# A change to a kernel

A Trainium2 kernel in raw Bass. Each change is traced through the code before it is run; then its result is given, and at the end why.

## The inputs

From the reference program:

~~~python
kernel_name = 'mk_xattn_ffn_d2_seqx_r8_4cdc60'
~~~

The reference program's inputs, by name, type and shape:

~~~text
x: float32 [2, 512, 128]
ctx_1024: float32 [2, 77, 128]
mask_Bx1x1xS2_if1: int32 [2, 1, 1, 77]
L0_xattn_Wq: float32 [128, 128]
L0_xattn_bq: float32 [128]
L0_xattn_Wk: float32 [128, 128]
L0_xattn_bk: float32 [128]
L0_xattn_Wv: float32 [128, 128]
L0_xattn_bv: float32 [128]
L0_xattn_Wo: float32 [128, 128]
L0_xattn_bo: float32 [128]
L0_ffn_rW1: float32 [64, 128]
L0_ffn_rb1: float32 [64]
L0_ffn_ln_g: float32 [64]
L0_ffn_ln_b: float32 [64]
L0_ffn_rW2: float32 [8, 64]
L0_ffn_rb2: float32 [8]
L0_ffn_qW: float32 [8, 128, 128]
L0_ffn_qb: float32 [8, 128]
L0_ffn_kW: float32 [8, 128, 128]
L0_ffn_kb: float32 [8, 128]
L0_ffn_vW: float32 [8, 128, 128]
L0_ffn_vb: float32 [8, 128]
L0_ffn_oW: float32 [8, 128, 128]
L0_ffn_ob: float32 [8, 128]
L1_xattn_W: float32 [128, 128]
L1_xattn_b: float32 [128]
L1_ffn_Wqkv: float32 [6, 128, 3072]
L1_ffn_q_scale: float32 [6, 64]
L1_ffn_k_scale: float32 [6, 64]
L1_ffn_Wo: float32 [6, 1024, 128]
L1_ffn_ln_g: float32 [6, 128]
L1_ffn_ln_b: float32 [6, 128]
L1_ffn_W1: float32 [6, 128, 682]
L1_ffn_b1: float32 [6, 682]
L1_ffn_W2: float32 [6, 341, 128]
L1_ffn_b2: float32 [6, 128]
~~~

## The kernel

This version passes the check below. Parts that the changes do not touch are left out, as marked.

~~~python
from contextlib import ExitStack
import concourse.bass as bass
from concourse import mybir
F32 = mybir.dt.float32
BF16 = mybir.dt.bfloat16
I32 = mybir.dt.int32
ALU = mybir.AluOpType
ACT = mybir.ActivationFunctionType
AX = mybir.AxisListType
B, S, E, SC = 2, 512, 128, 77
NT = B * S // 128
TB = S // 128
H, DH = 16, 8
HG = 4
NE, RH = 8, 64
DEPTH, HL, DL, W = 6, 16, 64, 32
INNER = HL * DL
HP = HL // 2
FI = 341
FC = ((0, 128), (128, 128), (256, 85))
# ... lines 21 to 24 left out
class Memory:
    def __init__(self, nc, ctx):
        self.nc, self.ctx = nc, ctx
# ... lines 28 to 39 left out
        self.PM = self.ps("PM", [128, 2, 512])
        self.PV = self.ps("PV", [128, 512])
        self.PX = self.ps("PX", [128, 512])
    def within(self, ctx):
        self.ctx = ctx
        return self
    def sb(self, name, shape, dt=F32):
        return self.ctx.enter_context(self.nc.sbuf_tensor(name, shape, dt))
    def ps(self, name, shape):
        return self.ctx.enter_context(self.nc.psum_tensor(name, shape, F32))
    def sem(self, name):
        return self.ctx.enter_context(self.nc.semaphore(name))
class Chain:
    def __init__(self, eng, sem):
        self.eng, self.sem, self.n = eng, sem, 0
# ... lines 55 to 62 left out
class Event:
    def __init__(self, sem, per, credit=0):
        self.sem, self.per, self.credit = sem, per, credit
    def at(self, layer, idx):
        return layer * self.per + (idx + 1 + self.credit)
class Norm:
    def __init__(self, m, name, src, dst, transposed=True):
        self.m, self.src, self.dst, self.transposed = m, src, dst, transposed
# ... lines 71 to 104 left out
def stage_a(nc, shared, d):
    with ExitStack() as ctx:
        m = shared.within(ctx)
        X, XNT, CTX, CTXT, PA, PM, PV, PX = m.X, m.XNT, m.CTX, m.CTXT, m.PA, m.PM, m.PV, m.PX
        WQ, WK, WV = (m.sb(n, [128, HG * 128]) for n in ("WQ", "WK", "WV"))
        WO = m.sb("WO", [128, HG, E])
        BQ, BK = m.sb("BQ", [128, HG]), m.sb("BK", [128, HG])
# ... lines 112 to 114 left out
        QT, V = m.sb("QT", [128, B, HG, S]), m.sb("V", [SC, B, HG * 128])
        KT = m.sb("KT", [128, B, HG, 4, SC])
        P = m.sb("P", [128, 2, H, SC])
# ... lines 118 to 128 left out
        mixed, mixed_out = m.sem("a_mixed"), m.sem("a_mixed_out")
        projected, added = m.sem("a_projected"), m.sem("a_added")
        NPROJ = 2 * HG + 1
        with nc.Block() as block:
# ... lines 133 to 204 left out
            def _(act):
# ... lines 206 to 212 left out
                for b in range(B):
                    for i in range(NPROJ):
                        k = b * NPROJ + i
                        act.wait_ge(prod, k + 1)
                        if i == NPROJ - 1:
                            ins = nc.scalar.activation(V[:, b, :], PA[0:SC, k % 4, :], ACT.Copy)
                        elif i % 2 == 0:
                            ins = nc.scalar.activation(QT[:, b, i // 2, :], PA[:, k % 4, :], ACT.Identity, bias=BQ[:, i // 2:i // 2 + 1])
                        else:
                            for j in range(4):
                                r = slice(32 * j, 32 * j + 32)
                                ins = nc.scalar.activation(KT[r, b, i // 2, j, :], PA[r, k % 4, 0:SC], ACT.Identity, bias=BK[r, i // 2:i // 2 + 1])
# ... lines 225 to 276 left out
def stage_b_router(nc, shared, d, GATE):
    with ExitStack() as ctx:
        m = shared.within(ctx)
        X, XNT, PA, PM, PV, PX = m.X, m.XNT, m.PA, m.PM, m.PV, m.PX
# ... lines 281 to 396 left out
KQ = TERMS * DH
# ... lines 398 to 419 left out
    before = len(EARLY) if first else len(EARLY) - 3 + e * USES
# ... lines 421 to 423 left out
def stage_b_experts(nc, shared, d, GATE):
    with ExitStack() as ctx:
        m = shared.within(ctx)
        X, XNT, PA, PM, PV, PX = m.X, m.XNT, m.PA, m.PM, m.PV, m.PX
# ... lines 428 to 447 left out
        filled, drained = m.sem("e_filled"), m.sem("e_drained")
# ... lines 449 to 453 left out
        mixed, mixed_out = m.sem("e_mixed"), m.sem("e_mixed_out")
# ... lines 455 to 457 left out
        with nc.Block() as block:
            @block.sync
            def _(sp):
# ... lines 461 to 465 left out
                def take_out(e, b):
                    k = e * B + b
                    for i in range(2):
                        sp.wait_ge(parted, k * 2 + (i + 1))
                        for part, (at, n) in enumerate(RUNS):
                            for r in range(2):
                                x = PARTS[64 * r:64 * r + 64, i]
                                src = x[:, part:part + 1, :].broadcast_to([64, n, S]) if i == 0 else x[:, 0:n, :]
# ... lines 474 to 480 left out
                def slot(e, g, first, last):
# ... lines 482 to 490 left out
                    if g == 2 and not last:
                        sp.wait_ge(filled, use(e, 1, "v"))
                        load(VW, "vWT", e + 1, v_in)
                    if g == 1 and not first:
                        sp.wait_ge(filled, use(e, 0, "o"))
# ... lines 496 to 500 left out
                sp.wait_ge(keys_set, 1)
# ... lines 502 to 510 left out
            def _(pool):
                gp = nc.gpsimd
                def split(e, b, first_use):
                    for i in range(2):
                        k = (e * B + b) * 2 + i
                        pool.wait_ge(drained, first_use + i)
                        if not (isinstance(k, int) and k < 2):
                            pool.wait_ge(parked, (e * B + b) * PARK)
                        pool.sem_inc(pool_passed, 1)
# ... lines 520 to 524 left out
                        pool.sem_inc(pool_passed, 1)
# ... lines 526 to 528 left out
                def split_maxima(e, g):
                    k, x = e * NG + g, NM[:, g % 2]
                    pool.wait_ge(maxed, k * 16 + 16)
                    pool.sem_inc(pool_passed, 1)
# ... lines 533 to 536 left out
                    pool.sem_inc(pool_passed, 1)
# ... lines 538 to 560 left out
            def _(pe):
                def scratch(n):
                    if not (isinstance(n, int) and n == 1):
                        pe.wait_ge(drained, n - 1)
                def proj(e, b, what, n):
# ... lines 566 to 569 left out
                    pe.matmul(PX[:, :], lhsT=w[:, 0:E], rhs=XNT[:, b * S:(b + 1) * S], start=True, stop=True).then_inc(filled, 1)
                def values(e, b, n):
# ... lines 572 to 577 left out
                    mm.then_inc(filled, 1)
                def turn4(src, n):
# ... lines 580 to 583 left out
                    mm.then_inc(filled, 1)
# ... lines 585 to 587 left out
                def out_proj(e, n, b):
# ... lines 589 to 594 left out
                    mm.then_inc(filled, 1)
                def query_major(e, g, s, rs=(0, 1)):
                    t, hp, b = s // 2, 2 * (g % HG) + 1 - s % 2, g // HG
                    if g % HG == 0 and s == 0 and 0 in rs:
                        pe.wait_ge(spread, (e * B + b) * SPREAD + SPREAD)
                    for r in rs:
# ... lines 601 to 603 left out
                        pe.matmul(PM[:, r, :], lhsT=QX[64 * r:64 * r + KQ, b, hp, t * 128:(t + 1) * 128],
                                  rhs=KX[64 * r:64 * r + KQ, b, hp, :], start=True, stop=True).then_inc(qscored, 1)
                def key_major(e, g, s):
                    f = (e * NG + g) * 8 + s
                    kt, pair, b = s // 2, s % 2, g // HG
                    hp = 2 * (g % HG) + pair
# ... lines 610 to 617 left out
                def mix(e, g, kt):
# ... lines 619 to 625 left out
                    mm.then_inc(mixed, 1)
# ... lines 627 to 683 left out
            def _(act):
                s_ = nc.scalar
                def exps(e, g, s):
                    kt, pair, k = s // 2, s % 2, (e * NG + g) * 4
                    act.wait_ge(kscored, (e * NG + g) * 8 + (s + 1))
                    if not (isinstance(k, int) and k + kt < 4):
                        act.wait_ge(mixed, k + (kt - 3))
                    s_.activation(PT[:, kt, pair * 2 * S:(pair + 1) * 2 * S], PA[:, 2 * pair:2 * pair + 2, :].rearrange("p a b -> p (a b)"),
                                  ACT.Exp, scale=SCALE).then_inc(exped, 1)
                def proj_out(e, b, what, n):
                    k = (e * B + b) * 2
                    act.wait_ge(filled, n)
# ... lines 696 to 698 left out
                    s_.activation(Q32[:, i, :], PX[:, :], ACT.Identity, bias=bias[:, :]).then_inc(drained, 1)
                def values_out(b, n):
                    act.wait_ge(filled, n)
                    s_.activation(VP[:, b, :, :, 0:DH], PX[:, :].rearrange("p (t h d) -> p t h d", t=TB, h=H), ACT.Copy).then_inc(drained, 1)
                def rows_out(e, g, n):
                    k = e * NG + g
                    act.wait_ge(filled, n)
                    if not (isinstance(k, int) and k < 2):
                        act.wait_ge(rows_in, (k - 1) * 64)
                    s_.activation(ROWS[:, g % 2, :], PX[0:12, :], ACT.Copy).then_inc(drained, 1)
                def rows_sent(g, n):
                    act.wait_ge(drained, n)
                    for j in range(4):
                        at = 64 * (j % 2) + KQ
                        act.dma_start(QX[at:at + 3, g // HG, 2 * (g % HG) + j // 2, :], ROWS[3 * j:3 * j + 3, g % 2, :]).then_inc(rows_in, 16)
                def mix_out(k, g):
                    act.wait_ge(mixed, 4 * k + 4)
                    s_.activation(AVS[:, g % 2, :], PV[:, :], ACT.Copy).then_inc(mixed_out, 1)
                def ont_out(n):
                    act.wait_ge(filled, n)
                    s_.activation(ONT[:, :], PX[:, :], ACT.Copy).then_inc(drained, 1)
# ... lines 720 to 752 left out
            def _(dve):
                v = nc.vector
                def maxima(e, g, s):
                    t, pair = s // 2, 1 - s % 2
                    for r in range(2):
                        j = 2 * pair + r
                        dve.wait_ge(qscored, (e * NG + g) * 16 + (2 * s + r + 1))
                        v.tensor_reduce(NM[:, g % 2, t, j, 0:1], PM[:, r, :], AX.X, ALU.max, negate=True).then_inc(maxed, 1)
                def normalise(e, g, n, k):
                    b, hg = g // HG, g % HG
                    dve.wait_ge(filled, n)
# ... lines 764 to 769 left out
                    v.tensor_tensor(ON[:, b, :, hg * 32:(hg + 1) * 32].rearrange("p t (j d) -> p t j d", j=4), av[:, :, :, 0:DH],
                                    bc(RSG[:, :, :], 3, [128, TB, 4, DH]), ALU.mult).then_inc(drained, 1)
                def add_out(b, n):
                    dve.wait_ge(filled, n)
                    x = X[:, b * TB:(b + 1) * TB, :]
                    v.tensor_tensor(x, x, PX[:, :].rearrange("p (t e) -> p t e", t=TB), ALU.add).then_inc(drained, 1)
                def slot(e, g, first, last):
# ... lines 777 to 779 left out
                    for s in range(8):
# ... lines 781 to 783 left out
                        elif not (last and g >= NG - 2):
# ... lines 785 to 803 left out
def stage_c(nc, shared, d, V):
    with ExitStack() as ctx:
        m = shared.within(ctx)
        X, XNT, CTX, CTXT, PA, PM, PX = m.X, m.XNT, m.CTX, m.CTXT, m.PA, m.PM, m.PX
        WT, BIAS = m.sb("CW", [128, E]), m.sb("CBIAS", [128, E])
        P, PT, CO = m.sb("CP", [128, NT, SC]), m.sb("CPT", [SC, NT * 128]), m.sb("CO", [128, NT * 128])
        MAX, SUM, REC = m.sb("CMAX", [128, NT]), m.sb("CSUM", [128, NT]), m.sb("CREC", [128, NT])
        norm = Norm(m, "c_norm", X, m.XN)
        names = "loaded scored shifted exped weighted turned turned_out mixed mixed_out projected step"
        q = {x: m.sem("c_" + x) for x in names.split()}
        with nc.Block() as block:
# ... lines 815 to 821 stand in the diff
                sp.dma_start(BIAS[:, :], d["c_b"].partition_broadcast(128)).then_inc(q["loaded"], 16)
            @block.tensor
            def _(pe):
                norm.tensor(pe)
                for b in range(B):
                    pe.wait_ge(norm.done, b + 1)
                    for t in range(TB):
                        n = b * TB + t
                        mm = pe.matmul(PA[:, b, t * 128:t * 128 + SC], lhsT=XNT[:, n * 128:(n + 1) * 128], rhs=CTXT[:, b * SC:(b + 1) * SC],
# ... lines 831 to 833 left out
                for n in range(NT):
                    mm = turn(m, pe, PM[0:SC, n // TB, (n % TB) * 128:(n % TB + 1) * 128], P[:, n, :])
                mm.then_inc(q["turned"], 1)
                pe.wait_ge(q["turned_out"], 1)
                for b in range(B):
                    mm = pe.matmul(PA[:, 2 + b, :], lhsT=CTX[:, b, :], rhs=PT[:, b * S:(b + 1) * S], start=True, stop=True)
                mm.then_inc(q["mixed"], 1)
                pe.wait_ge(q["mixed_out"], 1)
                pe.wait_ge(q["loaded"], 32)
                for n in range(NT):
                    mm = pe.matmul(PM[:, n // TB, (n % TB) * 128:(n % TB + 1) * 128], lhsT=CO[:, n * 128:(n + 1) * 128], rhs=WT[:, :],
# ... lines 845 to 847 left out
            def _(act):
# ... lines 849 to 853 left out
                s.activation(PT[:, :].rearrange("p (b q) -> p b q", b=B), PM[0:SC, :, :], ACT.Copy).then_inc(q["turned_out"], 1)
                act.wait_ge(q["mixed"], 1)
                s.activation(CO[:, :].rearrange("p (b q) -> p b q", b=B), PA[:, 2:4, :], ACT.Copy).then_inc(q["mixed_out"], 1)
            @block.vector
            def _(dve):
# ... lines 859 to 863 left out
                dve.wait_ge(q["scored"], 1)
                chain.link(v.tensor_reduce(MAX[:, :], sc, AX.X, ALU.max))
                v.tensor_tensor(P[:, :, :], sc, bc(MAX[:, :], 2, wide), ALU.subtract).then_inc(q["shifted"], 1)
                dve.wait_ge(q["exped"], 1)
                chain.link(v.tensor_reduce(SUM[:, :], P[:, :, :], AX.X, ALU.add))
                chain.link(v.reciprocal(REC[:, :], SUM[:, :]))
                v.tensor_tensor(P[:, :, :], P[:, :, :], bc(REC[:, :], 2, wide), ALU.mult).then_inc(q["weighted"], 1)
                dve.wait_ge(q["projected"], 1)
# ... lines 872 to 885 stand in the diff
            at = 10 * (c + 1)
            if k <= NT:
                order.append((k, at, "proj", (k, c)))
            if c == 0 and 0 <= o < NT:
                order.append((k, at + -1, "pturn", o))
            if c == 1 and 0 <= s < NT:
                order.append((k, at + 1, "exp", s))
            if c == 2 and 0 <= s < NT:
                order.append((k, at + 3, "weigh", s))
            if c in (1, 2) and 0 <= o < NT:
                order.append((k, at + 4, ("mix", "oturn")[c - 1], o))
            if c == 3 and 0 <= o < NT:
                order.append((k, at + 5, "out", o))
# ... lines 899 to 906 stand in the diff
class Bank:
    def __init__(self, filled, drained, uses):
        self.filled, self.drained = filled, drained
        self.first, self.body, self.last = ([(back, u) for back, name, n in order for u in uses(name, n)] for order in (FIRST, BODY, LAST))
    def number(self, layer, use_):
        back = int((1, use_) in self.body)
        body = layer + back
        if isinstance(body, int) and body == 0:
            return self.first.index((back, use_)) + 1
        before = (body - 1) * len(self.body) + len(self.first)
        if isinstance(body, int) and body == DEPTH:
            return before + (self.last.index((back, use_)) + 1)
        return before + (self.body.index((back, use_)) + 1)
def stage_d(nc, shared, d, V, out):
    with ExitStack() as ctx:
        m = shared.within(ctx)
        X, Y, PA, PM, PV, PX = m.X, m.Y, m.PA, m.PM, m.PV, m.PX
        WQKV, WO = m.sb("DWQKV", [128, 3 * INNER]), m.sb("DWO", [128, HP, E])
# ... lines 925 to 927 left out
        SCL, ROT = m.sb("DSCL", [128, 4, DL]), m.sb("DROT", [128, 4, TB, DL])
        TAB = m.sb("DTAB", [128, 4, TB, DL])
        MASK = m.sb("DMASK", [128, 2, DL])
        HALF = m.sb("DHALF", [128, 8])
        XS = m.sb("DXS", [128, B, W + S])
        RAW, SQ = m.sb("DRAW", [128, 2, 512]), m.sb("DSQ", [128, 2, 512])
        R1, R2, QR = m.sb("DR1", [128, 2, 512]), m.sb("DR2", [128, 2, 512]), m.sb("DQR", [128, 4, 512])
        SS, RN = m.sb("DSS", [128, 2, 8]), m.sb("DRN", [128, 2, 8])
        QT = m.sb("DQT", [128, 2, HP, 128])
# ... lines 937 to 942 stand in the diff
        norm = Norm(m, "d_norm", X, Y, transposed=False)
        step, padded, const = m.sem("d_step"), m.sem("d_padded"), m.sem("d_const")
# ... lines 945 to 950 stand in the diff
        tables = ev("tables", 1)
        def bank(name, uses):
# ... lines 953 to 959 stand in the diff
        joined, rooted = ev("joined", 4 * NT), ev("rooted", 4 * NT)
        roped = ev("roped", 4 * NT, 2)
        turned, turned_out = ev("turned", 4 * NT, 4), ev("turned_out", 4 * NT, 1)
        scored, masked, maxed = ev("scored", NT), ev("masked", NT, 1), ev("maxed", NT)
        shifted, exped, wsum, wrec = (ev(x, NT) for x in ("shifted", "exped", "wsum", "wrec"))
        pturned, pturned_out, mixed, weighted = (ev(x, 2 * NT) for x in ("pturned", "pturned_out", "mixed", "weighted"))
        oturned, ot_out = ev("oturned", 2 * NT, 4), ev("ot_out", 2 * NT, 2)
        added = ev("added", NT)
        xs = bank("xs", lambda name, n: [(name, n)] if name in ("shift", "f1a") else [])
        xl_made, xlt_out = ev("xl_made", B), ev("xlt_out", B)
        stat, aggr, lifted, fstd = ev("stat", B), ev("aggr", B), ev("lifted", B), ev("fstd", B)
        y_half, y_done = ev("y_half", B), ev("y_done", B, B)
        with nc.Block() as block:
            @block.sync
            def _(sp):
                def early(i):
                    sp.dma_start(WQKV[:, :], d["WqkvR"][i].rearrange("o p n -> (o p) n")).then_inc(w_in, 16)
                    sp.dma_start(SCL[:, :, :], d["scales"][i].broadcast_to([128, 4, DL])).then_inc(s_in, 16)
                flat = lambda x: x.rearrange("o p n -> (o p) n")
                def output(i):
                    sp.dma_start(WO[:, :, :].rearrange("p h e -> p (h e)"), flat(d["WoR"][i])).then_inc(o_in, 16)
                def late(i):
                    for dst, src in ((W1[:, :], flat(d["W1"][i])), (W2[:, :, :].rearrange("p c e -> p (c e)"), flat(d["W2R"][i])),
                                     (COLS[:, :], flat(d["cols"][i])), (B2[:, :], d["b2R"][i].broadcast_to([128, E]))):
# ... lines 984 to 1001 stand in the diff
            @block.gpsimd
            def _(pool):
                g = nc.gpsimd
                g.memset(HALF[:, :], -0.5).then_inc(padded, 1)
                g.memset(XS[:, :, :], 0.0).then_inc(padded, 1)
                g.memset(KT[:, :, :, 0:W], 0.0).then_inc(padded, 1)
                pool.wait_ge(padded, 3)
                pool.wait_ge(const, 32)
                pool.sem_inc(roped.sem, roped.credit)
                def piece(layer, name, n):
                    if name == "shift" and n == 0:
                        pool.wait_ge(s_in, layer * 16 + 16)
                        pool.wait_ge(rotated.sem, rotated.at(layer, -1))
                        pool.sem_inc(pool_passed, 1)
                        for i in range(4):
                            ins = g.tensor_tensor(TAB[:, i, :, :], ROT[:, i, :, :], bc(SCL[:, i, :], 1, [128, TB, DL]), ALU.mult)
                        ins.then_inc(tables.sem, 1)
                    elif name == "proj" and n[0] < NT:
                        k = 4 * n[0] + n[1]
                        r1, r2, rn = (x[:, k % 2, :] for x in (R1, R2, RN))
                        qr = QR[:, k % 4, :]
                        pool.wait_ge(rotated.sem, rotated.at(layer, k))
                        pool.wait_ge(turned.sem, turned.at(layer, k - 4))
                        g.tensor_tensor(qr, r1, r2, ALU.add).then_inc(joined.sem, 1)
                        pool.wait_ge(floored.sem, floored.at(layer, k))
                        g.tensor_tensor(rn, rn, HALF[:, 0:8], ALU.pow).then_inc(rooted.sem, 1)
                        pool.wait_ge(joined.sem, joined.at(layer, k))
                        pool.wait_ge(rooted.sem, rooted.at(layer, k))
                        g.tensor_tensor(qr.rearrange("p (h e) -> p h e", h=8), qr.rearrange("p (h e) -> p h e", h=8),
                                        bc(rn, 2, [128, 8, DL]), ALU.mult).then_inc(roped.sem, 1)
                    elif name == "f1b":
                        pool.wait_ge(lifted.sem, lifted.at(layer, n))
                        g.tensor_tensor(m.RSTD[:, 0:TB], m.STD[:, 0:TB], HALF[:, 0:TB], ALU.pow).then_inc(fstd.sem, 1)
                for back, name, n in FIRST:
                    piece(0, name, n)
                with pool.Fori(1, DEPTH) as layer:
                    for back, name, n in BODY:
                        piece(layer - back, name, n)
                for back, name, n in LAST:
                    piece(DEPTH - back, name, n)
            @block.tensor
            def _(pe):
                for e in (turned, oturned):
                    pe.sem_inc(e.sem, e.credit)
                pe.wait_ge(padded, 3)
                def piece(layer, name, n):
                    def wait(e, idx):
                        pe.wait_ge(e.sem, e.at(layer, idx))
                    def free(bank_, use_):
                        number = bank_.number(layer, use_)
                        if not (isinstance(number, int) and number == 1):
                            pe.wait_ge(bank_.drained, number - 1)
                    def proj(n, c):
                        b, t = divmod(n, TB)
                        wv = WQKV[:, 2 * INNER:].rearrange("p (h r e) -> p r h e", r=2, e=DL)
                        k = 4 * n + c
                        if n < NT:
                            if t == 0 and c == 0:
                                pe.wait_ge(xs.drained, xs.number(layer, ("shift", b)))
                            if k == 0:
                                pe.wait_ge(w_in, layer * 16 + 16)
                            free(pm0, ("qk", k))
                            pe.matmul(PM[:, 0, :], lhsT=XS[:, b, W + t * 128:W + (t + 1) * 128], rhs=WQKV[:, c * 512:(c + 1) * 512],
                                      start=True, stop=True).then_inc(pm0.filled, 1)
                        if n:
                            wait(roped, k - 4)
                            wait(turned_out, k - 5)
# ... lines 1069 to 1081 stand in the diff
                        wait(masked, n - 1)
                        pe.sem_inc(pe_passed, 1)
                        for hp in range(HP):
                            for w in range(4):
                                for par in range(2):
                                    r = slice(64 * par, 64 * par + 64)
                                    mm = pe.matmul(PA[32 * w:32 * w + 32, par, hp * DL:(hp + 1) * DL],
                                                   lhsT=QT[r, n % 2, hp, w * W:(w + 1) * W],
                                                   rhs=KT[r, b, hp, t * 128 + w * W:t * 128 + (w + 2) * W], start=True, stop=True)
                        mm.then_inc(scored.sem, 1)
                    def pturn(n):
                        wait(exped, n)
                        for q in range(2):
                            wait(ot_out, 2 * (n - 1) + q)
                            for i in range(4):
                                hp = 4 * q + i
                                src = P[:, n % 2, 2 * hp:2 * hp + 2, :].rearrange("p h k -> p (h k)")
                                mm = turn(m, pe, PA[:, 2 + q, i * 128:(i + 1) * 128], src)
# ... lines 1100 to 1111 stand in the diff
                        for q in range(2):
                            wait(weighted, 2 * n + q)
                            for i in range(4):
                                hp = 4 * q + i
                                src = P[:, n % 2, 2 * hp:2 * hp + 2, :].rearrange("p h k -> p (h k)")
                                mm = turn(m, pe, PA[:, 2 + q, i * 128:(i + 1) * 128], src)
                            mm.then_inc(oturned.sem, 1)
                    def out_proj(n):
# ... lines 1120 to 1122 left out
                        free(pv, ("out", n))
                        for hp in range(HP):
                            mm = pe.matmul(PV[:, 0:E], lhsT=OT[:, hp, :], rhs=WO[:, hp, :], start=hp == 0, stop=hp == HP - 1)
                        mm.then_inc(pv.filled, 1)
                    def turn_batch(what, b, src):
                        free(pv, (what, b))
                        for t in range(TB):
                            mm = turn(m, pe, PV[:, t * 128:(t + 1) * 128], src(t))
                        mm.then_inc(pv.filled, 1)
                    if name == "shift":
                        wait(y_done, n - B)
                        turn_batch(name, n, lambda t: Y[:, n * TB + t, :])
                    elif name == "proj":
                        proj(*n)
                    elif name == "score":
                        score(n)
                    elif name == "pturn":
                        pturn(n)
                    elif name == "mix":
# ... lines 1142 to 1149 left out
                    elif name == "f1b":
                        pe.wait_ge(xs.drained, xs.number(layer, ("f1a", n)))
# ... lines 1152 to 1155 left out
                    elif name == "f3":
                        c = n % 3
                        at, k = FC[c]
# ... lines 1159 to 1162 left out
                        pe.matmul(PM[0:k, 0, :], lhsT=W1[:, FI + at:FI + at + k], rhs=XLT[:, :], start=True, stop=True).then_inc(pm0.filled, 1)
                        free(pm1, ("a", n))
                        pe.matmul(PM[0:k, 1, :], lhsT=W1[:, at:at + k], rhs=XLT[:, :], start=True, stop=True).then_inc(pm1.filled, 1)
                    elif name == "f4":
                        pe.wait_ge(pm1.drained, pm1.number(layer, ("a", 3 * n + 2)))
# ... lines 1168 to 1172 left out
                        mm.then_inc(pv.filled, 1)
# ... lines 1174 to 1181 left out
            def _(act):
                s = nc.scalar
                norm.scalar(act)
                for e in (turned_out, ot_out):
                    act.sem_inc(e.sem, e.credit)
                act.wait_ge(padded, 3)
                def piece(layer, name, n):
                    def wait(e, idx):
                        act.wait_ge(e.sem, e.at(layer, idx))
                    def drained(bank_, use_):
                        act.wait_ge(bank_.drained, bank_.number(layer, use_))
                    def shift(b):
                        act.wait_ge(pv.filled, pv.number(layer, (name, b)))
                        s.activation(XS[0:64, b, W:W + S], PV[0:64, :], ACT.Copy).then_inc(xs.filled, 1)
                        s.activation(XS[64:128, b, W + 1:W + S], PV[64:128, 0:S - 1], ACT.Copy).then_inc(pv.drained, 1)
                        drained(pv, (name, b))
                        s.sem_inc(xs.drained, 1)
                    if name == "shift":
                        shift(n)
                    elif name == "proj":
                        n, c = n
                        k = 4 * n + c
                        if n < NT:
                            act.wait_ge(pm0.filled, pm0.number(layer, ("qk", k)))
                            wait(rotated, k - 2)
                            s.activation(RAW[:, k % 2, :], PM[:, 0, :], ACT.Copy).then_inc(pm0.drained, 1)
                        if n:
                            wait(turned, k - 4)
                            hp, nb, tb = (c % 2) * 4, (n - 1) // TB, (n - 1) % TB
                            dst = QT[:, (n - 1) % 2, hp:hp + 4, :] if c < 2 else KT[:, nb, hp:hp + 4, W + tb * 128:W + (tb + 1) * 128]
                            s.activation(dst, PX[:, :].rearrange("p (h q) -> p h q", h=4), ACT.Copy).then_inc(turned_out.sem, 1)
                        if n < NT:
# ... lines 1214 to 1224 stand in the diff
                    elif name == "pturn":
                        for q in range(2):
                            wait(pturned, 2 * n + q)
                            s.activation(PT[:, 4 * q:4 * q + 4, :], PA[:, 2 + q, :].rearrange("p (h q) -> p h q", h=4), ACT.Copy).then_inc(pturned_out.sem, 1)
                    elif name == "oturn":
                        for q in range(2):
                            wait(oturned, 2 * n + q)
                            s.activation(OT[:, 4 * q:4 * q + 4, :], PA[:, 2 + q, :].rearrange("p (h q) -> p h q", h=4), ACT.Copy).then_inc(ot_out.sem, 1)
                    elif name == "f1a":
                        shift(n)
                    elif name == "f2":
                        act.wait_ge(r_in, layer * 64 + 64)
                        act.wait_ge(pv.filled, pv.number(layer, (name, n)))
                        s.activation(XLT[:, :], PV[:, :], ACT.Identity, bias=COLS[:, 1:2], scale=COLS[:, 0:1]).then_inc(pv.drained, 1)
                        drained(pv, (name, n))
                        s.sem_inc(xlt_out.sem, 1)
                    elif name == "f3":
                        k = FC[n % 3][1]
                        act.wait_ge(pm0.filled, pm0.number(layer, ("gate", n)))
                        if n >= 2:
                            drained(pm1, ("a", n - 2))
                        s.activation(GE[0:k, n % 2, :], PM[0:k, 0, :], ACT.Gelu, bias=COLS[0:k, 5 + n % 3:6 + n % 3]).then_inc(pm0.drained, 1)
                for back, name, n in FIRST:
                    piece(0, name, n)
                with act.Fori(1, DEPTH) as layer:
                    for back, name, n in BODY:
                        piece(layer - back, name, n)
                for back, name, n in LAST:
                    piece(DEPTH - back, name, n)
            @block.vector
            def _(dve):
# ... lines 1256 to 1260 left out
                for e in (summed, rotated, masked, y_done):
                    dve.sem_inc(e.sem, e.credit)
                def piece(layer, name, n):
                    def wait(e, idx):
                        dve.wait_ge(e.sem, e.at(layer, idx))
                    def stands(bank_, use_):
                        dve.wait_ge(bank_.filled, bank_.number(layer, use_))
                    def drained(bank_, use_):
                        dve.wait_ge(bank_.drained, bank_.number(layer, use_))
                    if name == "proj" and n[0] < NT:
# ... lines 1271 to 1275 left out
                        if k == 0:
                            wait(tables, 0)
                        dve.wait_ge(pm0.drained, pm0.number(layer, ("qk", k)))
                        wait(roped, k - 2)
                        v.tensor_tensor(r1, x, bc(tab[:, 0], 1, [128, 8, DL]), ALU.mult).then_inc(step, 1)
# ... lines 1281 to 1286 left out
                    elif name == "score":
# ... lines 1288 to 1290 left out
                        v.tensor_tensor(p.rearrange("p (h r) k -> p r h k", r=2), PA[:, 0:2, :].rearrange("p r (h k) -> p r h k", h=HP),
                                        bc(bc(MASK[:, int(t > 0), :], 1, [128, HP, DL]), 1, [128, 2, HP, DL]), ALU.add).then_inc(masked.sem, 1)
# ... lines 1293 to 1295 left out
                        v.tensor_tensor(p, p, bc(MAX[:, n % 2, :], 2, [128, HL, DL]), ALU.subtract).then_inc(shifted.sem, 1)
# ... lines 1297 to 1301 left out
                    elif name == "mix":
                        wait(wrec, n)
                        for q in range(2):
                            h = slice(8 * q, 8 * q + 8)
                            wait(mixed, 2 * n + q)
                            v.tensor_tensor(P[:, n % 2, h, :], PA[:, 2 + q, :].rearrange("p (h e) -> p h e", h=8),
                                            bc(REC[:, n % 2, h], 2, [128, 8, DL]), ALU.mult).then_inc(weighted.sem, 1)
                    elif name == "out":
                        stands(pv, (name, n))
                        v.tensor_tensor(Y[:, n, :], Y[:, n, :], PV[:, 0:E], ALU.add).then_inc(pv.drained, 1)
                        drained(pv, (name, n))
                        dve.sem_inc(added.sem, 1)
                    elif name == "f1b":
                        stands(pv, (name, n))
                        for t in range(TB):
                            ins = v.bn_stats(m.ST[:, t, :], PV[:, t * 128:(t + 1) * 128])
                        ins.then_inc(stat.sem, 1)
                        wait(stat, n)
                        dve.sem_inc(dve_passed, 1)
                        for t in range(TB):
                            ins = v.bn_aggr(m.MV[:, t, :], m.ST[:, t, :])
                        ins.then_inc(aggr.sem, 1)
# ... lines 1324 to 1326 left out
                        for t in range(TB):
                            ins = v.tensor_scalar(XL[:, t, :], PV[:, t * 128:(t + 1) * 128], m.MV[:, t, 0:1], m.RSTD[:, t:t + 1],
                                                  ALU.subtract, ALU.mult)
                        ins.then_inc(pv.drained, 1)
                        drained(pv, (name, n))
                        dve.sem_inc(xl_made.sem, 1)
                    elif name == "f3":
# ... lines 1334 to 1336 left out
                        stands(pm1, ("a", n))
                        drained(pm0, ("gate", n))
                        v.scalar_tensor_tensor(U[0:k, c, :], PM[0:k, 1, :], COLS[0:k, 2 + c:3 + c], GE[0:k, n % 2, :],
                                               ALU.add, ALU.mult).then_inc(pm1.drained, 1)
                    elif name == "f4":
# ... lines 1342 to 1344 left out
                        stands(pv, (name, n))
                        v.tensor_tensor(y, y, PV[:, :].rearrange("p (t e) -> p t e", t=TB), ALU.add).then_inc(pv.drained, 1)
                        drained(pv, (name, n))
                        dve.sem_inc(y_done.sem, 1)
                for back, name, n in FIRST:
                    piece(0, name, n)
                with dve.Fori(1, DEPTH) as layer:
                    for back, name, n in BODY:
                        piece(layer - back, name, n)
                for back, name, n in LAST:
                    piece(DEPTH - back, name, n)
                for n in range(NT):
                    v.tensor_tensor(m.XN[:, n, :], X[:, n, :], Y[:, n, :], ALU.add).then_inc(finished, 1)
def build(nc, d, out):
    with ExitStack() as ctx:
        shared = Memory(nc, ctx)
        GATE = shared.sb("GATE", [128, NT, NE])
# ... lines 1362 to 1368 stand in the diff
    f = np.float32
    half = np.arange(0, DL, 2, dtype=f)
    inv_freq = (f(1.0) / f(10000.0) ** (half / f(DL))).astype(f)
    pos = np.arange(S, dtype=f)
    freqs = pos[:, None] * inv_freq[None, :]
    freqs = np.concatenate([freqs, freqs], -1)
    base = ((half + f(0.4 * DL)) / f(1.4 * DL)).astype(f)
    power = ((pos - S // 2) / (W // 2)).astype(f)
    scale = base[None, :] ** power[:, None]
    scale = np.concatenate([scale, scale], -1)
    sign = np.where(np.arange(DL) < DL // 2, -1, 1).astype(f)
    cos, sin = np.cos(freqs), np.sin(freqs) * sign
    rot = np.stack([cos * scale, sin * scale, cos / scale, sin / scale]).astype(f)
    rot = rot.reshape(4, TB, 128, DL).transpose(2, 0, 1, 3)
    i, j = np.arange(W)[:, None], np.arange(2 * W)[None, :]
    seen = (j - W <= i) & (j >= i)
# ... lines 1385 to 1387 left out
    first[0:W, 0:W] = NEG
# ... lines 1389 to 1433 left out
    for i, (at, k) in enumerate(FC):
# ... lines 1435 to 1447 left out
~~~

## The check

Each version is built for the chip and then run in the instruction-level simulator with its race detector on. The run must end, and the outputs must be finite and agree with the reference within bounds. A version can fail by a data race, a semaphore race, a deadlock, NaN or inf, wrong values, a read of memory that it has not written, or a refusal by the build. The simulator fills memory that was never written with NaN and refuses most reads of bytes that still belong to an earlier tile.

## Change 1, to the kernel above

~~~diff
--- before.py
+++ after.py
@@ -815,7 +815,7 @@
             @block.gpsimd
             def _(pool):
                 for par in range(2):
-                    nc.gpsimd.memset(V[64 * par:64 * par + 64, :, :, :, 1 - par, :], 0.0)
+                    nc.gpsimd.memset(V[64 * par:64 * par + 64, :, :, 1 - par, :, :], 0.0)
             @block.sync
             def _(sp):
                 sp.dma_start(WT[:, :], d["c_WT"]).then_inc(q["loaded"], 16)
@@ -872,14 +872,19 @@
                 chain.link(v.tensor_tensor(X[:, :, :], X[:, :, :], PM[:, :, :].rearrange("p b (t e) -> p (b t) e", t=TB), ALU.add))
                 dve.wait_ge(q["loaded"], 32)
                 chain.link(v.tensor_tensor(X[:, :, :], X[:, :, :], bc(BIAS[:, :], 1, [128, NT, E]), ALU.add))
+PERIOD = NT + 1
 def layer_order():
     forward = {(0, 0): [("f1a", None)], (0, 1): [("f1b", None)], (1, 0): [("f2", None)],
                (1, 1): [("f3", 0)], (1, 2): [("f3", 1), ("f3", 2)], (1, 3): [("f4", None)]}
     order = []
     for k in range(NT + 5):
         s, o = k - 2, k - 3
+        if k == PERIOD:
+            order.append((k, -5, "early", None))
         if 0 <= s < NT:
             order.append((k, 0, "score", s))
+        if 1 <= k <= NT:
+            order.append((k, 5, "vin", k - 1))
         if k in (0, TB):
             order.append((k, 1, "shift", k // TB))
         for c in range(4):
@@ -899,8 +904,13 @@
             for b in range(B):
                 for name, x in forward.get((k - TB * (b + 1) - 3, c), []):
                     order.append((k, at + (1 if name in ("f1a", "f2") else 6), name, b if x is None else 3 * b + x))
+        if k < NT:
+            order.append((k, 48, "vout", k))
+        if k == NT + 2:
+            order.append((k, 49, "output", None))
+        if k == NT + 4:
+            order.append((k, 49, "late", None))
     return order
-PERIOD = NT + 1
 FIRST = [(0, name, n) for k, at, name, n in layer_order() if k < PERIOD]
 LAST = [(1, name, n) for k, at, name, n in layer_order() if k >= PERIOD]
 BODY = [(k // PERIOD, name, n) for k, at, name, n in sorted(layer_order(), key=lambda x: (x[0] % PERIOD, x[1], -x[0]))]
@@ -937,6 +947,8 @@
         KT = m.sb("DKT", [128, B, HP, W + S])
         P = m.sb("DP", [128, 2, HL, DL])
         MAX, SUM, REC = (m.sb(n, [128, 2, HL]) for n in ("DMAX", "DSUM", "DREC"))
+        VT = m.sb("DVT", [128, 2, 2, 512])
+        vpark = nc.dram_tensor("d_vpark", (B, W + S, 2, HP * DL), F32, kind="Internal").ap()
         PT, OT = m.sb("DPT", [128, HP, 128]), m.sb("DOT", [128, HP, 128])
         XL, XLT = m.XN[:, 0:TB, :], m.XN[:, TB:NT, :].rearrange("p t e -> p (t e)")
         GE, U = m.XNT[:, :].rearrange("p (i n) -> p i n", i=2), m.sb("DU", [128, 3, S])
@@ -945,6 +957,7 @@
         w_in, s_in = m.sem("d_w_in"), m.sem("d_s_in")
         o_in, r_in = m.sem("d_o_in"), m.sem("d_r_in")
         finished, stored = m.sem("d_finished"), m.sem("d_stored")
+        sp_passed, zeroed, vparked, vloaded = m.sem("d_sp_passed"), m.sem("d_zeroed"), m.sem("d_vparked"), m.sem("d_vloaded")
         pe_passed, pool_passed, dve_passed = m.sem("d_pe_passed"), m.sem("d_pool_passed"), m.sem("d_dve_passed")
         def ev(name, per, credit=0):
             return Event(m.sem("d_" + name), per, credit)
@@ -953,7 +966,7 @@
             return Bank(m.sem(f"d_{name}_filled"), m.sem(f"d_{name}_drained"), uses)
         pv = bank("pv", lambda name, n: [(name, n)] if name in ("shift", "out", "f1a", "f1b", "f2", "f4") else [])
         pm0 = bank("pm0", lambda name, n: [("qk", 4 * n[0] + n[1])] if name == "proj" and n[0] < NT else [("gate", n)] if name == "f3" else [])
-        pm1 = bank("pm1", lambda name, n: [("v", 4 * n[0] + n[1])] if name == "proj" and n[0] < NT else [("a", n)] if name == "f3" else [])
+        pm1 = bank("pm1", lambda name, n: [("v", 2 * n[0] + n[1] // 2)] if name == "proj" and n[0] < NT and n[1] % 2 == 0 else [("a", n)] if name == "f3" else [])
         squared = ev("squared", 4 * NT)
         summed, rotated = ev("summed", 4 * NT, 2), ev("rotated", 4 * NT, 2)
         floored = ev("floored", 4 * NT)
@@ -984,18 +997,63 @@
                         sp.dma_start(dst, src).then_inc(r_in, 16)
                 sp.dma_start(ROT[:, :, :, :], d["rot"]).then_inc(const, 16)
                 sp.dma_start(MASK[:, :, :], d["band"]).then_inc(const, 16)
+                def vout(layer, n):
+                    b, t = divmod(n, TB)
+                    sp.wait_ge(pm1.drained, pm1.number(layer, ("v", 2 * n + 1)))
+                    sp.sem_inc(sp_passed, 1)
+                    if not (isinstance(layer, int) and layer == 0):
+                        sp.wait_ge(vloaded, 64 * (layer * NT + n))
+                        sp.sem_inc(sp_passed, 1)
+                    sp.dma_start(vpark[b, W + t * 128:W + (t + 1) * 128, :, :].rearrange("p r e -> p (r e)"),
+                                 VT[:, n % 2, :, :].rearrange("p r e -> p (r e)")).then_inc(vparked, 16)
+                def vin(layer, n):
+                    b, t = divmod(n, TB)
+                    sp.wait_ge(vparked, 16 * (layer * NT + n + 1))
+                    sp.sem_inc(sp_passed, 1)
+                    if not (isinstance(layer, int) and layer == 0 and n < 3):
+                        sp.wait_ge(mixed.sem, mixed.at(layer, 2 * (n - 3 if n >= 3 else (-2, -1, -3)[n]) + 1))
+                        sp.sem_inc(sp_passed, 1)
+                    for par in range(2):
+                        for half in range(2):
+                            at = t * 128 + W * half
+                            dst = V[64 * par + W * half:64 * par + W * half + W, n % 3, :, par, :, :].rearrange("p w h e -> p w (h e)")
+                            src = vpark[b, at:at + 4 * W, par, :].rearrange("(w j) e -> j w e", j=W)
+                            sp.dma_start(dst, src).then_inc(vloaded, 16)
+                def piece(layer, name, n, nxt):
+                    if name == "vout":
+                        vout(layer, n)
+                    elif name == "vin":
+                        vin(layer, n)
+                    elif name == "early" and nxt is not None:
+                        sp.wait_ge(pm0.filled, pm0.number(layer, ("qk", 4 * NT - 1)))
+                        sp.sem_inc(sp_passed, 1)
+                        sp.wait_ge(tables.sem, tables.at(layer, 0))
+                        sp.sem_inc(sp_passed, 1)
+                        early(nxt)
+                    elif name == "output" and nxt is not None:
+                        sp.wait_ge(pv.filled, pv.number(layer, ("out", NT - 1)))
+                        sp.sem_inc(sp_passed, 1)
+                        output(nxt)
+                    elif name == "late" and nxt is not None:
+                        sp.wait_ge(y_done.sem, y_done.at(layer, B - 1))
+                        sp.sem_inc(sp_passed, 1)
+                        late(nxt)
                 early(slice(0, 1))
                 output(slice(0, 1))
                 late(slice(0, 1))
+                sp.wait_ge(padded, 3)
+                for b in range(B):
+                    sp.dma_start(vpark[b, 0:W, :, :].rearrange("j r (q e) -> (j r q) e", e=HP * W),
+                                 KT[:, b, :, 0:W]).then_inc(zeroed, 16)
+                sp.wait_ge(zeroed, 32)
+                for back, name, n in FIRST:
+                    piece(0, name, n, None)
                 with sp.Fori(1, DEPTH) as layer:
                     nxt = bass.ds(layer, 1)
-                    sp.wait_ge(pm1.filled, pm1.number(layer - 1, ("v", 4 * NT - 1)))
-                    sp.wait_ge(tables.sem, tables.at(layer, -1))
-                    early(nxt)
-                    sp.wait_ge(pv.filled, pv.number(layer - 1, ("out", NT - 1)))
-                    output(nxt)
-                    sp.wait_ge(y_done.sem, y_done.at(layer, -1))
-                    late(nxt)
+                    for back, name, n in BODY:
+                        piece(layer - back, name, n, nxt)
+                for back, name, n in LAST:
+                    piece(DEPTH - back, name, n, None)
                 sp.wait_ge(finished, NT)
                 sp.dma_start(out.rearrange("b (t p) e -> p (b t) e", p=128), m.XN[:, :, :]).then_inc(stored, 16)
                 sp.wait_ge(stored, 16)
@@ -1069,13 +1127,11 @@
                             for i in range(4):
                                 mm = turn(m, pe, PX[:, i * 128:(i + 1) * 128], QR[:, k % 4, i * 128:(i + 1) * 128])
                             mm.then_inc(turned.sem, 1)
-                        if n < NT:
-                            free(pm1, ("v", k))
+                        if n < NT and c % 2 == 0:
+                            free(pm1, ("v", 2 * n + c // 2))
                             pe.sem_inc(pe_passed, 1)
-                            keys = XS[:, b, k % 16 * W:(k % 16 + 2) * W]
-                            for par in range(2):
-                                mm = pe.matmul(PM[64 * par:64 * par + 64, 1, :], lhsT=keys, rhs=wv[:, par], start=True, stop=True)
-                            mm.then_inc(pm1.filled, 1)
+                            pe.matmul(PM[:, 1, :], lhsT=XS[:, b, W + t * 128:W + (t + 1) * 128], rhs=wv[:, c // 2],
+                                      start=True, stop=True).then_inc(pm1.filled, 1)
                     def score(n):
                         b, t = divmod(n, TB)
                         wait(turned_out, 4 * n + 3)
@@ -1100,12 +1156,12 @@
                             mm.then_inc(pturned.sem, 1)
                     def mix(n):
                         wait(pturned_out, 2 * n + 1)
-                        pe.wait_ge(pm1.drained, pm1.number(layer, ("v", 4 * n + 3)))
+                        pe.wait_ge(vloaded, 64 * (layer * NT + n + 1))
                         pe.sem_inc(pe_passed, 1)
                         for hp in range(HP):
                             for w in range(4):
                                 mm = pe.matmul(PA[32 * w:32 * w + 32, 2 + hp // 4, hp % 4 * 128:(hp % 4 + 1) * 128], lhsT=PT[:, hp, w * W:(w + 1) * W],
-                                               rhs=V[:, n % 4, w, hp].rearrange("p r e -> p (r e)"), start=True, stop=True)
+                                               rhs=V[:, n % 3, w, :, hp, :], start=True, stop=True)
                             if hp % 4 == 3:
                                 mm.then_inc(mixed.sem, 1)
                     def oturn(n):
@@ -1214,11 +1270,11 @@
                             drained(pm0, ("qk", k))
                             wait(summed, k - 2)
                             s.activation(SQ[:, k % 2, :], RAW[:, k % 2, :], ACT.Square).then_inc(squared.sem, 1)
-                            act.wait_ge(pm1.filled, pm1.number(layer, ("v", k)))
-                            for par in range(2):
-                                r = slice(64 * par, 64 * par + 64)
-                                ins = s.activation(V[r, n % 4, c, :, par, :], PM[r, 1, :].rearrange("p (h e) -> p h e", h=HP), ACT.Copy)
-                            ins.then_inc(pm1.drained, 1)
+                            if c % 2 == 0:
+                                act.wait_ge(pm1.filled, pm1.number(layer, ("v", 2 * n + c // 2)))
+                                if c == 0 and not (isinstance(layer, int) and layer == 0 and n < 2):
+                                    act.wait_ge(vparked, 16 * (layer * NT + n - 1))
+                                s.activation(VT[:, n % 2, c // 2, :], PM[:, 1, :], ACT.Copy).then_inc(pm1.drained, 1)
                     elif name == "exp":
                         wait(shifted, n)
                         s.activation(P[:, n % 2], P[:, n % 2], ACT.Exp, scale=QK_SCALE).then_inc(exped.sem, 1)
@@ -1362,7 +1418,7 @@
         stage_a(nc, shared, d)
         stage_b_router(nc, shared, d, GATE)
         stage_b_experts(nc, shared, d, GATE)
-        V = shared.within(ctx).sb("DV", [128, 4, 4, HP, 2, DL])
+        V = shared.within(ctx).sb("DV", [128, 3, 4, 2, HP, DL])
         stage_c(nc, shared, d, V)
         stage_d(nc, shared, d, V, out)
 def constants(np):
~~~

### Trace

1. Hunks in order.
 - Stage C memset: zeroes `V[64*par.., :, :, 1-par, :, :]` under a new axis order.
 - `layer_order`: adds `early`, `vin`, `vout`, `output` and `late`; `PERIOD` = 9 moves up.
 - Stage D memory: `VT` [128,2,2,512] and DRAM `vpark` (2,544,2,512).
 - Semaphores `sp_passed`, `zeroed`, `vparked`, `vloaded`.
 - `pm1` uses drop to 16 `v` per layer plus 6 `a`.
 - SP: `vout`, `vin`, `piece`, zero rows, and the loop rewritten over FIRST/BODY/LAST.
 - PE: one V matmul at even `c`; `mix` waits on `vloaded` and reads `V[:, n % 3, w, :, hp, :]`.
 - ACT: copies `PM[:,1,:]` to `VT`.
 - `V` becomes [128,3,4,2,HP,DL].

2. Space and memset. `V` goes from 64 KiB to 48 KiB per partition and `VT` adds 8 KiB, so the total shrinks. The memset indexes slot, window, then the opposite parity, which leaves exactly the block that `vin` never writes for those partitions. Every byte of `V` that `mix` reads is written.

3. Window arithmetic. Window `w` of tile `t` needs padded rows t*128+32w to +63. `vin` reads row t*128+32*half+32w+j into partition 64*par+32*half+j. For t=3, half=1 the slice ends at 384+32+128 = 544, the exact length. `mix` contracts `PT` rows 64*par+key against those partitions, and the zero blocks remove the other parity. `vout` stores (r e) from `VT[:, n%2, c//2]`, with r = c//2 from `wv[:, c//2]`. Values and layout agree.

4. Zero rows. `vpark[b,0:W]` becomes 128 x 256, and the source `KT[:, b, :, 0:W]` is 128 x 8 x 32, 32768 elements on both sides. SP waits `padded` 3, then `zeroed` 32, before any `vin`. Do the differing shapes trouble the builder? The printed lines do not decide it; the counts match, so no fault is established.

5. `pm1` numbering. A layer uses v 0..15 and a 0..5. `vout` waits for v(2n+1), the second copy of the tile. `free` makes PE wait for the preceding drain before the next fill, so that count implies both `VT` halves are written.

6. `VT` reuse. ACT at c=0 waits `vparked` 16*(8L+n-1). For n=2, L=0 that is 16, the store of tile 0 and the last reader of slot 0; for n=0, L=1 it is 112, tile 6; for n=1 it is 128, tile 7. Can two stores share `vparked` in flight? On SP the order is vout n (k=n, 48), vin n (k=n+1, 5), vout n+1 (k=n+1, 48), and vin n waits 16*(8L+n+1). One store is outstanding at a time, so that wait is sound.

7. `V` slot reuse. vin 3 waits mixed index 1, count 2, tile 0. In layer L, n=0 waits 16L-2 (tile 6), n=1 waits 16L (tile 7), n=2 waits 16L-4 (tile 5). Each is the last user of that slot, so this closes.

8. Weight reloads. `early` waits pm0 qk 31, which PE issues after the c=2 V matmul of tile 7; the Trainium skill's TensorE page states that matmuls complete in program order, so `WQKV` is no longer read. `tables.at(L-1,0)` equals L, as before. `y_done.at(L-1,1)` = 2L+2, as before. `output` follows out 7 at k=10, at 45 against 49. No reload precedes its readers on the printed lines.

9. Could SP block PE in a circle? In the body, position 0 gives early, then vout 0. PE at position 0 needs only `early`. mix 7 sits at position 1 and vin 1, which needs it, at position 2. `late` at position 3 needs f4 at k=12, at 46. vin 3 at position 4 needs mix 0 at position 3. No cycle appears.

10. Overwriting `vpark`. In layers from 1 on, `vout` waits `vloaded` 64*(8L+n), every load issued so far, so old rows have been read. In layer 0 the rows have no earlier reader, and `if not (isinstance(layer, int) and layer == 0):` skips this wait.

11. That skipped wait has another role. `vin` ends each of its four DMAs with `.then_inc(vloaded, 16)`. `mix(n)` waits `vloaded, 64 * (layer * NT + n + 1)`. In layer 1, vout n+1 holds SP until loads through n are complete, so vin n+1 cannot contribute early. What does that in layer 0?

12. First trips of layer 0. vin 0 issues at k=1 after `vparked` 16. vout 1 waits only for `pm1.drained`. vin 1 waits `vparked` 32 and, as n < 3, skips the mixed wait. vin 2 does likewise at k=3, slot 5. mix 0 is at k=3, slot 24. Nothing orders the arrival of vin 0's 64 before the issue of vin 1 or vin 2. Tile 1's V matmul reads `XS` and `WQKV`, not `V`, so no indirect edge through tile 0's loads appears.

13. Thus at mix 0, `vloaded >= 64` can be met by, say, 48 from vin 0 and 16 from vin 1. The middle trip is alike: vin 5 waits for mix 2, which gives loads through 2, so vin 3, 4 and 5 may overlap while mix 3 waits for 256. The same SP queue is no closure: the Trainium skill's DMA page says completion is not FIFO per issuing engine, and that two DMAs in flight on one semaphore can satisfy a wait before the earlier has landed.

14. The consequence is a wait that different increments can meet, and behind it a read of `V[:, 0]` while a vin 0 DMA may still write it. The wait is the first object at fault. In actual simulated timing vin 0 would most likely land long before mix 0, so values may come out right; only the detector's ordering test decides.

15. Weighing: layouts, counts, slot reuse and SP order close. The builder's view of the differing DMA shapes in step 4 stays a small risk. The strongest finding is the shared `vloaded` in layer 0, unordered between consecutive tiles while later layers are serialised by `vout`. The forecast is a semaphore race on `vloaded` at `mix`.

Verdict before the run: it fails with a semaphore race (chance of passing: 35 in 100).

### Result

The version passed the check. It also gave the right result on a Trainium2 chip.

## Why change 1 passed

A near version failed with a data race:

~~~text
RaceCondition: Single-core race (core 0)
WRITE(DWQKV) without proper synchronization with prior op READ(DWQKV) which is PE instruction #5076, but this WRITE is only synchronized with PE instructions through #5067. The current op is SDMA packets on HWDGE queue of SP (qSPDynamicHW) engines 0,1,2,3,4,5,6,7,8,9,10,11,12,13,14,15 (#376 on engine 0).
Prior Instruction I-9358 :  PE Matmult wait:S[d_pm0_drained]>=31 out=[dt.float32@PM_set:[[1024, 128], [1, 512]]] in=[dt.float32@DWQKV_set+1536:[[3072, 128], [1, 512]], dt.float32@DXS_set+960:[[1088, 128], [1, 128]]] start_tensor_calc=True stop_tensor_calc=True tile_size=(128, 128) tile_position=(0, 0)  update:S[d_pm0_filled]++1
[cut]
~~~

From that version to this one (the hunks that bear on the fault; 3 others are left out):

~~~diff
--- before.py
+++ after.py
@@ -1022,12 +1026,16 @@
                         vin(layer, n)
                     elif name == "early" and nxt is not None:
-                        sp.wait_ge(pm1.filled, pm1.number(layer, ("v", 2 * NT - 1)))
+                        sp.wait_ge(pm0.filled, pm0.number(layer, ("qk", 4 * NT - 1)))
+                        sp.sem_inc(sp_passed, 1)
                         sp.wait_ge(tables.sem, tables.at(layer, 0))
+                        sp.sem_inc(sp_passed, 1)
                         early(nxt)
                     elif name == "output" and nxt is not None:
                         sp.wait_ge(pv.filled, pv.number(layer, ("out", NT - 1)))
+                        sp.sem_inc(sp_passed, 1)
                         output(nxt)
                     elif name == "late" and nxt is not None:
                         sp.wait_ge(y_done.sem, y_done.at(layer, B - 1))
+                        sp.sem_inc(sp_passed, 1)
                         late(nxt)
                 early(slice(0, 1))
~~~

The near version broke at the reload of `WQKV`. In each projection step the qk matmul comes first, and the V matmul now runs only at even `c`. The last V use of tile 7 is therefore at `c=2`, and qk 31 at `c=3` still reads `WQKV` after it. `sp.wait_ge(pm0.filled, pm0.number(layer, ("qk", 4 * NT - 1)))` waits for that last reader; by the TensorE page, matmuls complete in program order.

The near version waited on `pm1.filled` for `("v", 2 * NT - 1)`. Its message names a PE read at `DWQKV_set+1536`, which is 3*512, hence `c=3`, with `d_pm0_drained>=31`: qk 31 of layer 0. The reload was ordered only through #5067, likely the tile 7 V matmul. The message says nothing about the added `sp_passed` increments.

The shared `vloaded` is closed in layer 0 by `sp.wait_ge(vparked, 16 * (layer * NT + n + 1))`. Store n+1 is issued after load n on SP, its 128 rows use 16 engines, and vin n+1 waits for all 16 increments. The DMA page's rule decides: an increment lands only after every earlier write from its engine. How the detector credits this is not printed.

The trace in hindsight. Step 12 went wrong: "Nothing orders the arrival of vin 0's 64 before the issue of vin 1 or vin 2." It searched for a wait on `vloaded` and did not follow the `vparked` wait it had just quoted. SP issues vin 0, then vout 1, then vin 1; reaching 32 needs store 1's increment from all 16 engines, each behind that engine's writes for vin 0, data and `vloaded` increments alike.

Step 13's mix of 48 and 16 and its overlap of vin 3, 4 and 5 are false for the same reason; store 4 separates vin 3 from vin 4. Step 14's wait that different increments can meet, step 15's "unordered between consecutive tiles" and the verdict rest on it and fall with it. Its DMA citation is true, but the page's counterexample is a later DMA on one engine. Step 11's serialising wait in later layers is not the only protection.

Step 8 closed the near version's fault correctly by naming qk 31. The recounts in steps 6, 7 and 9 hold.

To carry over. When matmuls are thinned out, recheck which one reads a reloaded weight last. When loads share a semaphore, check whether a fully awaited 16-engine store between them on the queue orders them through strongly ordered increments.
